# A change to a kernel

A Trainium2 kernel in Tile for eight cores. Each change is traced through the code before it is run; then its result is given, and at the end why.

## The inputs

From the reference program:

~~~python
kernel_name = 'mk_sandwich_d1_jaxref_r4_893377'
~~~

The reference program's inputs, by name, type and shape, before any split over the cores:

~~~text
L0_attn_x: bfloat16 [16, 512, 256]
L0_attn_qkv_w: bfloat16 [256, 768]
L0_attn_qkv_b: bfloat16 [768]
L0_attn_rq_w: bfloat16 [256, 64]
L0_attn_rq_b: bfloat16 [64]
L0_attn_rkv_w: bfloat16 [256, 128]
L0_attn_rkv_b: bfloat16 [128]
L0_attn_rout_w: bfloat16 [64, 256]
L0_attn_rout_b: bfloat16 [256]
L0_attn_out_w: bfloat16 [256, 256]
L0_attn_out_b: bfloat16 [256]
L0_attn_gl_w: bfloat16 [16, 1]
L0_attn_gr_w: bfloat16 [16, 1]
L0_ffn_gate_w: bfloat16 [8, 256]
L0_ffn_w_gate: bfloat16 [8, 256, 352]
L0_ffn_w_up: bfloat16 [8, 256, 352]
L0_ffn_w_down: bfloat16 [8, 352, 256]
L0_ffn_sw_gate: bfloat16 [256, 704]
L0_ffn_sw_up: bfloat16 [256, 704]
L0_ffn_sw_down: bfloat16 [704, 256]
~~~

## The kernel

This version passes the check below. Lines that stand in the diff are not repeated here, as marked.

~~~python
import concourse.bass as bass
import concourse.tile as tile
from concourse import mybir
BF = mybir.dt.bfloat16
F32 = mybir.dt.float32
I32 = mybir.dt.int32
U32 = mybir.dt.uint32
A = mybir.AluOpType
ACT = mybir.ActivationFunctionType
X = mybir.AxisListType.X
NT = 8
EPS = 1e-5
def input_shard_spec():
    return {"L0_attn_x": (("core_a", "core_b", "hbm"), None, None)}
def kernel(tc, ins, outs):
    nc = tc.nc
# ... lines 17 to 27 stand in the diff
        xin = ins["L0_attn_x"].rearrange("b (t p) d -> p (b t) d", p=128)
        nc.sync.dma_start(out=x[:, 0:4], in_=xin[:, 0:4])
        wqkv = sb.tile([128, 2, 768], BF, name="wqkv")
        nc.scalar.dma_start(out=wqkv[:], in_=ins["L0_attn_qkv_w"].rearrange("(k p) f -> p k f", p=128))
        nc.sync.dma_start(out=x[:, 4:8], in_=xin[:, 4:8])
        wrq = sb.tile([128, 2, 64], BF, name="wrq")
        nc.scalar.dma_start(out=wrq[:], in_=ins["L0_attn_rq_w"].rearrange("(k p) f -> p k f", p=128))
        wrkv = sb.tile([128, 2, 128], BF, name="wrkv")
        nc.scalar.dma_start(out=wrkv[:], in_=ins["L0_attn_rkv_w"].rearrange("(k p) f -> p k f", p=128))
        brow = sb.tile([1, 768 + 64 + 128 + 256 + 32], BF, name="brow")
        O_RQ, O_RKV, O_OUT, O_GL, O_GR = 768, 832, 960, 1216, 1232
        nc.sync.dma_start(out=brow[:, 0:768], in_=ins["L0_attn_qkv_b"].rearrange("(o f) -> o f", o=1))
        nc.sync.dma_start(out=brow[:, O_RQ:O_RQ + 64], in_=ins["L0_attn_rq_b"].rearrange("(o f) -> o f", o=1))
        nc.sync.dma_start(out=brow[:, O_RKV:O_RKV + 128], in_=ins["L0_attn_rkv_b"].rearrange("(o f) -> o f", o=1))
# ... lines 42 to 50 stand in the diff
        nc.scalar.dma_start(out=gw[:], in_=ins["L0_ffn_gate_w"][:, :])
# ... lines 52 to 69 stand in the diff
        V.memset(onesf[:], 1.0)
        ident = sb.tile([128, 128], BF, name="ident")
        G.affine_select(ident[:], ones[:, 0:128], pattern=[[1, 128]], compare_op=A.is_equal, fill=0.0, base=0, channel_multiplier=-1)
        identf = sb.tile([128, 128], F32, name="identf")
        G.affine_select(identf[:], onesf[:], pattern=[[1, 128]], compare_op=A.is_equal, fill=0.0, base=0, channel_multiplier=-1)
        big = sb.tile([128, 256], BF, name="big")
        V.memset(big[:], 3.0e38)
        mmask = sb.tile([128, 256], BF, name="mmask")
# ... lines 78 to 88 stand in the diff
        G.affine_select(z0[:], onec[:], pattern=[[0, 1]], compare_op=A.is_equal, fill=0.0, base=0, channel_multiplier=1)
        z8 = sb.tile([128, 1], F32, name="z8")
        G.affine_select(z8[:], onec[:], pattern=[[0, 1]], compare_op=A.is_ge, fill=0.0, base=-8, channel_multiplier=1)
        pc = sb.tile([128, 16], BF, name="pc")
        V.memset(pc[:], 0.125)
# ... lines 94 to 101 stand in the diff
        G.memset(wkp[:], 0.0)
        bpad = sb.tile([1, 2, 16, 32], BF, name="bpad")
        V.memset(bpad[:], 0.0)
        for j, wp in ((0, wqp), (1, wkp)):
            G.tensor_copy(wp[:, :, :, 0:16], wqkv[:, :, j * 256:(j + 1) * 256].rearrange("p k (h d) -> p k h d", d=16))
            V.tensor_copy(bpad[:, j, :, 0:16], brow[:, j * 256:(j + 1) * 256].rearrange("p (h d) -> p h d", d=16))
        pb = bankB()
        for j in range(8):
            T.matmul(pb[:, j:j + 1], lhsT=bpad[:].rearrange("p a h d -> p (a h d)")[:, j * 128:(j + 1) * 128], rhs=ones[0:1, 0:1], start=True, stop=True)
        bqk = sb.tile([128, 8], F32, name="bqk")
# ... lines 112 to 130 stand in the diff
        V.tensor_copy(glr[:], pb[:, 0:32])
        def ext(dst, src, n, off):
            sv = src.rearrange("p (h d) -> p h d", d=16)
            tmp = wk.tile([128, 16, 16], F32, name="exttmp")
            V.tensor_tensor(tmp[0:n], sv, glr[0:n, off:off + 16].unsqueeze(1).to_broadcast([n, 16, 16]), A.mult)
            red = wk.tile([128, 16], F32, name="extred")
            V.tensor_reduce(red[0:n], tmp[0:n], X, A.add)
            V.tensor_copy(dst[:, :, 16], red[0:n])
            V.tensor_copy(dst[:, :, 0:16], sv)
        wve = sb.tile([128, 2, 16, 17], BF, name="wve")
        for k in range(2):
# ... lines 142 to 149 stand in the diff
        gwT = sb.tile([128, 2, 8], F32, name="gwT")
        V.tensor_copy(gwT[:].rearrange("p k e -> p (k e)"), pbt[:, 0:16])
        mv1 = sb.tile([128, NT, 2], F32, name="mv1")
        rs1 = sb.tile([128, NT], F32, name="rs1")
# ... lines 154 to 175 stand in the diff
                V.bn_aggr(mv1[:, t], st[:])
            rstd(rs1[:, 4 * b:4 * b + 4], mv1[:, 4 * b:4 * b + 4, 1])
            for t in range(4 * b, 4 * b + 4):
                V.tensor_scalar(xn[:, t], x[:, t], mv1[:, t, 0:1], rs1[:, t:t + 1], A.subtract, A.mult)
            bs = slice(512 * b, 512 * b + 512)
            pt = bankB(BF)
            pp = bankB()
            for k in range(2):
                if k:
                    pt = bankB(BF)
                for i in range(4):
                    t = 4 * b + i
                    T.transpose(pt[:, i * 128:(i + 1) * 128], xn[:, t, k * 128:(k + 1) * 128], ident[:])
                    T.matmul(pp[:, k * 64 + i * 16:k * 64 + i * 16 + 16], lhsT=xn[:, t, k * 128:(k + 1) * 128], rhs=poolm[:], start=True, stop=True)
                S.copy(xnT[:, k, bs], pt[:, 0:512])
            V.tensor_copy(poolT[:, :, b * 64:(b + 1) * 64], pp[:, 0:128].rearrange("p (k l) -> p k l", k=2))
            for g in range(4):
                for j, (wp, dst) in enumerate(((wqp, qT), (wkp, kT))):
                    pq = bankB()
                    for k in range(2):
                        T.matmul(pq[:], lhsT=wp[:, k, 4 * g:4 * g + 4].rearrange("p h d -> p (h d)"), rhs=xnT[:, k, bs], start=(k == 0), stop=(k == 1))
                    bias = bqk[:, j * 4 + g:j * 4 + g + 1]
                    if j == 0:
                        S.activation(dst[:, g, bs], pq[:], ACT.Identity, bias=bias)
                    else:
                        V.tensor_scalar(dst[:, g, bs], pq[:], bias, None, A.add)
            for i in range(4):
                t = 4 * b + i
                pv = bankB()
                for k in range(2):
                    T.matmul(pv[:, 0:272], lhsT=xnT[:, k, t * 128:(t + 1) * 128], rhs=wve[:, k].rearrange("p h d -> p (h d)"), start=(k == 0), stop=False)
                T.matmul(pv[:, 0:272], lhsT=ones[0:1, 0:128], rhs=bve[:].rearrange("p h d -> p (h d)"), start=False, stop=True)
                S.copy(vx[:, t, :, 0:17], pv[:, 0:272].rearrange("p (h d) -> p h d", d=17))
            pr = bankB()
            for k in range(2):
                T.matmul(pr[:], lhsT=wrqp[:, k].rearrange("p h d -> p (h d)"), rhs=xnT[:, k, bs], start=(k == 0), stop=(k == 1))
            V.tensor_scalar(rqT[:, bs], pr[:], brqk[:, 0:1], None, A.add)
            pr = bankB()
            for k in range(2):
                T.matmul(pr[:, 0:64], lhsT=wrkp[:, k].rearrange("p h d -> p (h d)"), rhs=poolT[:, k, b * 64:(b + 1) * 64], start=(k == 0), stop=(k == 1))
# ... lines 216 to 252 stand in the diff
            V.reciprocal(sm[:], sm[:])
# ... lines 254 to 310 stand in the diff
                V.tensor_copy(sm, pv[:, :, 17])
            r = wk.tile([128, 16], F32, name="r")
            V.reciprocal(r[:], sm)
            z = wk.tile([128, 16], F32, name="z")
            V.tensor_tensor(z[:], pv[:, :, 16], r[:], A.mult)
            V.tensor_tensor(z[:], z[:], rem[:, :, 16], A.add)
            e = wk.tile([128, 16], F32, name="e")
            S.activation(e[:], z[:], ACT.Exp, scale=-1.0)
            gt = wk.tile([128, 16], F32, name="gt")
            V.tensor_scalar(gt[:], e[:], 1.0, None, A.add)
            V.reciprocal(gt[:], gt[:])
            og = wk.tile([128, 16], F32, name="og")
            V.tensor_scalar(og[:], gt[:], -1.0, 1.0, A.mult, A.add)
            V.tensor_tensor(r[:], r[:], gt[:], A.mult)
            t1 = wk.tile([128, 16, 16], BF, name="t1")
            V.tensor_tensor(t1[:], pv[:, :, 0:16], r[:].unsqueeze(2).to_broadcast([128, 16, 16]), A.mult)
            t2 = wk.tile([128, 16, 16], BF, name="t2")
            V.tensor_tensor(t2[:], rem[:, :, 0:16], og[:].unsqueeze(2).to_broadcast([128, 16, 16]), A.mult)
            mx = wk.tile([128, 256], BF, name="mixed")
            V.tensor_tensor(mx[:], t1[:].rearrange("p h d -> p (h d)"), t2[:].rearrange("p h d -> p (h d)"), A.add)
            pt = bankB(BF)
            for k in range(2):
                T.transpose(pt[:, k * 128:(k + 1) * 128], mx[:, k * 128:(k + 1) * 128], ident[:])
            mT = wk.tile([128, 2, 128], BF, name="mT")
            S.copy(mT[:].rearrange("p a q -> p (a q)"), pt[:, 0:256])
            pa = bankB()
# ... lines 337 to 342 stand in the diff
            V.bn_aggr(mv[:], st[:])
# ... lines 344 to 350 stand in the diff
            V.bn_aggr(mv2[:], st2[:])
            rs2 = wk.tile([128, 1], F32, name="rs", bufs=4)
# ... lines 353 to 358 stand in the diff
            xfT = wk.tile([128, 2, 128], F32, name="xfT")
            S.copy(xfT[:].rearrange("p a q -> p (a q)"), pf[:, 0:256])
            V.tensor_copy(xn2T[:, :, t * 128:(t + 1) * 128], pf[:, 0:256].rearrange("p (a q) -> p a q", a=2))
# ... lines 362 to 437 stand in the diff
            cc.wait_inc(recv, 16, acquire=[every[:]])
        of = outs[0].rearrange("b s d -> (b s) d")
        for r in range(8):
            nc.sync.dma_start(out=of[r * 1024:(r + 1) * 1024, :].rearrange("(t p) d -> p t d", p=128), in_=every[:, r])
~~~

## The check

Each version is built for the chip and then run in the instruction-level simulator with its race detector on. The run must end, and the outputs must be finite and agree with the reference within bounds. A version can fail by a data race, a semaphore race, a deadlock, NaN or inf, wrong values, a read of memory that it has not written, or a refusal by the build. The simulator fills memory that was never written with NaN and refuses most reads of bytes that still belong to an earlier tile. Tile gives a tile its slot at its first write; tiles of one tag take their slots in the order in which the code first writes them, while other ready work may be reordered; a deadlock over slots is found when the kernel is built. The race detector takes semaphore waits and drains, with what follows from them, as order. Queue order serves between TensorE's matmuls and transposes, except in the row-tile case below; on another engine it does not order a compute instruction's write after an earlier compute instruction's read, whatever the distance. It also counts as data races, when nothing orders them, two engines on one PSUM bank and 32-partition quadrant, reads included; two matmuls from different row tiles of one tiling mode into one bank and quadrant; and two Pool instructions in which different Q7 cores both read or both write the same 16 partitions, the cores being counted from each operand's start partition. A wait on an engine's compute instruction covers its earlier compute instructions. Most reads of SBUF or PSUM bytes last written under another tensor's name are refused, padding included.

## Change 1, to the kernel above

~~~diff
--- before.py
+++ after.py
@@ -17,11 +17,12 @@
     V, S, G, T = nc.vector, nc.scalar, nc.gpsimd, nc.tensor
     sb = tc.sbuf_pool(name="sb", bufs=1)
     wk = tc.sbuf_pool(name="wk", bufs=2)
-    psA = tc.psum_pool(name="psA", bufs=2)
-    psB = tc.psum_pool(name="psB", bufs=4)
-    with sb as sb, wk as wk, psA as psA, psB as psB:
+    psA = tc.psum_pool(name="psA", bufs=3)
+    psB = tc.psum_pool(name="psB", bufs=5)
+    dr = tc.tile_pool(name="dram", bufs=1, space=bass.MemoryType.DRAM)
+    with sb as sb, wk as wk, psA as psA, psB as psB, dr as dram:
         def bankA():
-            return psA.tile([128, 1024], F32, name="pA", tag="pA")
+            return psA.tile([128, 512], F32, name="pA", tag="pA")
         def bankB(dt=F32):
             return psB.tile([128, 512 if dt is F32 else 1024], dt, name="pB", tag="pB")
         x = sb.tile([128, NT, 256], BF, name="x")
@@ -42,9 +43,12 @@
         nc.sync.dma_start(out=brow[:, O_OUT:O_OUT + 256], in_=ins["L0_attn_out_b"].rearrange("(o f) -> o f", o=1))
         nc.sync.dma_start(out=brow[:, O_GL:O_GL + 16], in_=ins["L0_attn_gl_w"].rearrange("f o -> o f"))
         nc.sync.dma_start(out=brow[:, O_GR:O_GR + 16], in_=ins["L0_attn_gr_w"].rearrange("f o -> o f"))
-        wro = sb.tile([65, 256], BF, name="wro")
-        nc.scalar.dma_start(out=wro[0:64], in_=ins["L0_attn_rout_w"][:, :])
-        nc.scalar.dma_start(out=wro[64:65], in_=ins["L0_attn_rout_b"].rearrange("(o f) -> o f", o=1))
+        wro = sb.tile([128, 256], BF, name="wro")
+        V.memset(wro[:], 0.0)
+        for h in range(4):
+            nc.scalar.dma_start(out=wro[32 * h:32 * h + 16], in_=ins["L0_attn_rout_w"][16 * h:16 * h + 16, :])
+        brr = sb.tile([1, 256], BF, name="brr")
+        nc.scalar.dma_start(out=brr[:], in_=ins["L0_attn_rout_b"].rearrange("(o f) -> o f", o=1))
         wo = sb.tile([128, 2, 256], BF, name="wo")
         nc.scalar.dma_start(out=wo[:], in_=ins["L0_attn_out_w"].rearrange("(k p) f -> p k f", p=128))
         gw = sb.tile([8, 256], BF, name="gw")
@@ -52,18 +56,21 @@
         swg = sb.tile([128, 2, 704], BF, name="swg")
         swu = sb.tile([128, 2, 704], BF, name="swu")
         swd = sb.tile([128, 6, 256], BF, name="swd")
-        nc.sync.dma_start(out=swg[:], in_=ins["L0_ffn_sw_gate"].rearrange("(k p) f -> p k f", p=128))
-        nc.sync.dma_start(out=swu[:], in_=ins["L0_ffn_sw_up"].rearrange("(k p) f -> p k f", p=128))
-        nc.sync.dma_start(out=swd[:, 0:5], in_=ins["L0_ffn_sw_down"][0:640].rearrange("(k p) f -> p k f", p=128))
-        nc.sync.dma_start(out=swd[0:64, 5], in_=ins["L0_ffn_sw_down"][640:704])
         weg = sb.tile([128, 8, 2, 352], BF, name="weg")
         weu = sb.tile([128, 8, 2, 352], BF, name="weu")
         wed = sb.tile([128, 8, 3, 256], BF, name="wed")
-        for e in range(8):
-            nc.sync.dma_start(out=weg[:, e], in_=ins["L0_ffn_w_gate"][e].rearrange("(k p) f -> p k f", p=128))
-            nc.sync.dma_start(out=weu[:, e], in_=ins["L0_ffn_w_up"][e].rearrange("(k p) f -> p k f", p=128))
-            nc.sync.dma_start(out=wed[:, e, 0:2], in_=ins["L0_ffn_w_down"][e, 0:256].rearrange("(k p) f -> p k f", p=128))
-            nc.sync.dma_start(out=wed[0:96, e, 2], in_=ins["L0_ffn_w_down"][e, 256:352])
+        def load_ffn():
+            nc.sync.dma_start(out=swg[:], in_=ins["L0_ffn_sw_gate"].rearrange("(k p) f -> p k f", p=128))
+            nc.sync.dma_start(out=swu[:], in_=ins["L0_ffn_sw_up"].rearrange("(k p) f -> p k f", p=128))
+            nc.sync.dma_start(out=swd[:, 0:5], in_=ins["L0_ffn_sw_down"][0:640].rearrange("(k p) f -> p k f", p=128))
+            nc.sync.dma_start(out=swd[0:64, 5], in_=ins["L0_ffn_sw_down"][640:704])
+            nc.sync.dma_start(out=weg[:].rearrange("p e k f -> p (e k) f"), in_=ins["L0_ffn_w_gate"].rearrange("e (k p) f -> p (e k) f", p=128))
+            nc.sync.dma_start(out=weu[:].rearrange("p e k f -> p (e k) f"), in_=ins["L0_ffn_w_up"].rearrange("e (k p) f -> p (e k) f", p=128))
+            for j in range(2):
+                nc.sync.dma_start(out=wed[:, :, j], in_=ins["L0_ffn_w_down"][:, 128 * j:128 * j + 128].rearrange("e p f -> p e f"))
+            nc.sync.dma_start(out=wed[:, :, 2], in_=ins["L0_ffn_w_down"][:, 224:352].rearrange("e p f -> p e f"))
+            G.memset(wed[0:32, :, 2], 0.0)
+        load_ffn()
         ones = sb.tile([128, 512], BF, name="ones")
         V.memset(ones[:], 1.0)
         onesf = sb.tile([128, 128], F32, name="onesf")
@@ -78,11 +85,10 @@
         G.affine_select(mmask[:, 0:128], big[:, 0:128], pattern=[[1, 128]], compare_op=A.is_gt, fill=0.0, base=0, channel_multiplier=-1)
         G.affine_select(mmask[:, 128:256], big[:, 128:256], pattern=[[-1, 128]], compare_op=A.is_ge, fill=0.0, base=0, channel_multiplier=1)
         V.memset(mmask[0:1, 128:129], 0.0)
-        zf = sb.tile([128, 64], BF, name="zf")
+        zf = sb.tile([128, 16], BF, name="zf")
         V.memset(zf[:], 0.0)
-        lmask = sb.tile([128, 4, 64], BF, name="lmask")
-        for i in range(4):
-            G.affine_select(lmask[:, i], zf[:], pattern=[[-8, 64]], compare_op=A.is_ge, fill=-30000.0, base=128 * i - 8, channel_multiplier=1)
+        lmask = sb.tile([128, 16], BF, name="lmask")
+        G.affine_select(lmask[:], zf[:], pattern=[[-8, 16]], compare_op=A.is_ge, fill=-30000.0, base=-8, channel_multiplier=1)
         onec = sb.tile([128, 1], F32, name="onec")
         V.memset(onec[:], 1.0)
         z0 = sb.tile([128, 1], F32, name="z0")
@@ -94,8 +100,8 @@
         poolm = sb.tile([128, 16], BF, name="poolm")
         G.affine_select(poolm[:], pc[:], pattern=[[-8, 16]], compare_op=A.is_ge, fill=0.0, base=0, channel_multiplier=1)
         G.affine_select(poolm[:], poolm[:], pattern=[[8, 16]], compare_op=A.is_ge, fill=0.0, base=7, channel_multiplier=-1)
-        epsc = sb.tile([128, 1], F32, name="epsc")
-        V.memset(epsc[:], EPS)
+        mhalf = sb.tile([128, 8], F32, name="mhalf")
+        V.memset(mhalf[:], -0.5)
         wqp = sb.tile([128, 2, 16, 32], BF, name="wqp")
         wkp = sb.tile([128, 2, 16, 32], BF, name="wkp")
         G.memset(wqp[:], 0.0)
@@ -112,19 +118,23 @@
         V.tensor_copy(bqk[:], pb[:, 0:8])
         wrqp = sb.tile([128, 2, 4, 32], BF, name="wrqp")
         wrkp = sb.tile([128, 2, 4, 32], BF, name="wrkp")
-        brp = sb.tile([1, 2, 4, 32], BF, name="brp")
+        brp = sb.tile([1, 3, 4, 32], BF, name="brp")
         G.memset(wrqp[:], 0.0)
         G.memset(wrkp[:], 0.0)
         V.memset(brp[:], 0.0)
+        wrvp = sb.tile([128, 2, 4, 32], BF, name="wrvp")
+        G.memset(wrvp[:], 0.0)
+        G.tensor_copy(wrvp[:, :, :, 0:16], wrkv[:, :, 64:128].rearrange("p k (h d) -> p k h d", d=16))
         G.tensor_copy(wrqp[:, :, :, 0:16], wrq[:].rearrange("p k (h d) -> p k h d", d=16))
         G.tensor_copy(wrkp[:, :, :, 0:16], wrkv[:, :, 0:64].rearrange("p k (h d) -> p k h d", d=16))
         V.tensor_copy(brp[:, 0, :, 0:16], brow[:, O_RQ:O_RQ + 64].rearrange("p (h d) -> p h d", d=16))
         V.tensor_copy(brp[:, 1, :, 0:16], brow[:, O_RKV:O_RKV + 64].rearrange("p (h d) -> p h d", d=16))
+        V.tensor_copy(brp[:, 2, :, 0:16], brow[:, O_RKV + 64:O_RKV + 128].rearrange("p (h d) -> p h d", d=16))
         pb = bankB()
-        for j in range(2):
+        for j in range(3):
             T.matmul(pb[:, j:j + 1], lhsT=brp[:, j].rearrange("p h d -> p (h d)"), rhs=ones[0:1, 0:1], start=True, stop=True)
-        brqk = sb.tile([128, 2], F32, name="brqk")
-        V.tensor_copy(brqk[:], pb[:, 0:2])
+        brqk = sb.tile([128, 3], F32, name="brqk")
+        V.tensor_copy(brqk[:], pb[:, 0:3])
         pb = bankB()
         T.matmul(pb[:, 0:32], lhsT=ones[0:1, 0:128], rhs=brow[:, O_GL:O_GL + 32], start=True, stop=True)
         glr = sb.tile([128, 32], F32, name="glr")
@@ -142,8 +152,10 @@
             ext(wve[:, k], wqkv[:, k, 512:768], 128, 0)
         bve = sb.tile([1, 16, 17], BF, name="bve")
         ext(bve[:], brow[:, 512:768], 1, 0)
-        wroe = sb.tile([65, 16, 17], BF, name="wroe")
-        ext(wroe[:], wro[:], 65, 16)
+        wroe = sb.tile([128, 16, 17], BF, name="wroe")
+        ext(wroe[:], wro[:], 128, 16)
+        bre = sb.tile([1, 16, 17], BF, name="bre")
+        ext(bre[:], brr[:], 1, 16)
         pbt = bankB(BF)
         for k in range(2):
             T.transpose(pbt[:, k * 8:(k + 1) * 8], gw[:, k * 128:(k + 1) * 128], ident[0:8, 0:8])
@@ -154,22 +166,22 @@
         xn = sb.tile([128, NT, 256], BF, name="xn", tag="xnm")
         xnT = sb.tile([128, 2, 1024], BF, name="xnT")
         qT = sb.tile([128, 4, 1024], BF, name="qT", tag="qy")
-        kT = sb.tile([128, 4, 1024], BF, name="kT")
+        kT = sb.tile([128, 4, 1024], BF, name="kT", tag="ky")
         vx = sb.tile([128, NT, 16, 18], BF, name="vx")
         V.memset(vx[:, :, :, 17:18], 1.0)
         rqT = sb.tile([128, 1024], BF, name="rqT")
         poolT = sb.tile([128, 2, 128], BF, name="poolT")
         rkbd = sb.tile([128, 2, 4, 64], BF, name="rkbd")
         G.memset(rkbd[:], 0.0)
-        rvT = sb.tile([64, 2, 64], BF, name="rvT")
-        rvbd = sb.tile([128, 2, 2, 4, 16], BF, name="rvbd")
+        rvbd = sb.tile([128, 2, 4, 64], BF, name="rvbd")
         G.memset(rvbd[:], 0.0)
+        rvo = sb.tile([128, 2, 2, 272], BF, name="rvo")
         def rstd(out, var):
+            n = var.shape[-1]
             tmp = wk.tile([128, 8], F32, name="lnv", bufs=4)
-            n = var.shape[-1]
-            S.activation(tmp[:, 0:n], var, ACT.Ln, bias=epsc[:])
-            S.activation(out, tmp[:, 0:n], ACT.Exp, scale=-0.5)
-        for b in range(2):
+            G.tensor_scalar(tmp[:, 0:n], var, EPS, None, A.add)
+            G.tensor_tensor(out, tmp[:, 0:n], mhalf[:, 0:n], A.pow)
+        def stage_a(b):
             for t in range(4 * b, 4 * b + 4):
                 st = wk.tile([128, 6], F32, name="st", bufs=4)
                 V.bn_stats(st[:], x[:, t])
@@ -216,37 +228,33 @@
             for h in range(4):
                 V.tensor_scalar(rkbd[32 * h:32 * h + 32, b, h], pr[32 * h:32 * h + 32, 0:64], brqk[32 * h:32 * h + 32, 1:2], None, A.add)
             pr = bankB()
-            for hh in range(2):
-                for k in range(2):
-                    T.matmul(pr[64 * hh:64 * hh + 64, 0:64], lhsT=poolT[:, k, b * 64:(b + 1) * 64], rhs=wrkv[:, k, 64:128], start=(k == 0), stop=False)
-                T.matmul(pr[64 * hh:64 * hh + 64, 0:64], lhsT=ones[0:1, 0:64], rhs=brow[:, O_RKV + 64:O_RKV + 128], start=False, stop=True)
-            for hh in range(2):
-                V.tensor_copy(rvbd[64 * hh:64 * hh + 64, b, 0, hh], pr[64 * hh:64 * hh + 64, hh * 16:hh * 16 + 16])
-                V.tensor_copy(rvbd[64 * hh:64 * hh + 64, b, 1, 2 + hh], pr[64 * hh:64 * hh + 64, 32 + hh * 16:32 + hh * 16 + 16])
+            for k in range(2):
+                T.matmul(pr[:, 0:64], lhsT=wrvp[:, k].rearrange("p h d -> p (h d)"), rhs=poolT[:, k, b * 64:(b + 1) * 64], start=(k == 0), stop=(k == 1))
+            for h in range(4):
+                V.tensor_scalar(rvbd[32 * h:32 * h + 32, b, h], pr[32 * h:32 * h + 32, 0:64], brqk[32 * h:32 * h + 32, 2:3], None, A.add)
+            for j in range(2):
+                pr = bankB()
+                T.matmul(pr[:, 0:272], lhsT=rvbd[:, b, 2 * j:2 * j + 2].rearrange("p h l -> p (h l)"), rhs=wroe[:].rearrange("p h d -> p (h d)"), start=True, stop=True)
+                S.copy(rvo[:, b, j], pr[:, 0:272])
         sums = sb.tile([128, NT, 16], F32, name="sums")
         x2 = sb.tile([128, NT, 256], F32, name="x2")
         c1 = sb.tile([128, NT], F32, name="c1")
         xn2T = sb.tile([128, 2, 1024], BF, name="xn2T")
-        comb = sb.tile([128, NT, 8], F32, name="comb")
-        iota8 = sb.tile([128, 8], F32, name="iota8")
-        G.iota(iota8[:], pattern=[[1, 8]], base=0, channel_multiplier=0, allow_small_or_imprecise_dtypes=True)
-        loT = [sb.tile([65, 128], BF, name=f"loT{i}") for i in range(2)]
-        for i in range(2):
-            V.memset(loT[i][64:65], 1.0)
-        def remote_out(t):
+        lgs = sb.tile([128, NT, 8], F32, name="lgs")
+        xrow = sb.tile([128, NT, 2, 260], BF, name="xrow")
+        PT = sb.tile([128, 4, 16, 256], BF, name="PT", tag="big32")
+        def latent(t):
             b, i = divmod(t, 4)
             nl = 16 * (i + 1)
             ps = bankB()
             psv = ps[:, 0:4 * nl].rearrange("p (h l) -> p h l", h=4)
             T.matmul(psv, lhsT=rqT[:, t * 128:(t + 1) * 128], rhs=rkbd[:, b, :, 0:nl], start=True, stop=False)
-            T.matmul(psv, lhsT=ident[:], rhs=lmask[:, i, 0:nl].unsqueeze(1).to_broadcast([128, 4, nl]), start=False, stop=True)
+            T.matmul(psv[:, :, nl - 16:nl], lhsT=ident[:], rhs=lmask[:].unsqueeze(1).to_broadcast([128, 4, 16]), start=False, stop=True)
             mx = wk.tile([128, 4], F32, name="lmx")
             V.tensor_reduce(mx[:], psv, X, A.max)
             dl = wk.tile([128, 4, 64], F32, name="ldl")
             V.tensor_tensor(dl[:, :, 0:nl], psv, mx[:].unsqueeze(2).to_broadcast([128, 4, nl]), A.subtract)
             pl = wk.tile([128, 4, 64], BF, name="lp")
-            if nl < 64:
-                G.memset(pl[:, :, nl:64], 0.0)
             S.activation(pl[:, :, 0:nl], dl[:, :, 0:nl], ACT.Exp, scale=0.25)
             sm = wk.tile([128, 4], F32, name="lsm")
             V.tensor_reduce(sm[:], pl[:, :, 0:nl], X, A.add)
@@ -254,57 +262,51 @@
             if i == 0:
                 V.tensor_scalar(sm[:], sm[:], z8[:], None, A.mult)
             pn = wk.tile([128, 4, 64], BF, name="lpn")
-            V.tensor_tensor(pn[:], pl[:], sm[:].unsqueeze(2).to_broadcast([128, 4, 64]), A.mult)
+            if nl < 64:
+                G.memset(pn[:, :, nl:64], 0.0)
+            V.tensor_tensor(pn[:, :, 0:nl], pl[:, :, 0:nl], sm[:].unsqueeze(2).to_broadcast([128, 4, nl]), A.mult)
             pt = bankB(BF)
             for j in range(2):
                 T.transpose(pt[:, j * 128:(j + 1) * 128], pn[:, 2 * j:2 * j + 2].rearrange("p h l -> p (h l)"), ident[:])
             pT = wk.tile([128, 2, 128], BF, name="lpT")
             S.copy(pT[:].rearrange("p a q -> p (a q)"), pt[:, 0:256])
-            po = bankB()
+            pr = bankB()
             for j in range(2):
-                T.matmul(po[0:64, 0:128], lhsT=rvbd[:, b, j].rearrange("p h d -> p (h d)"), rhs=pT[:, j], start=(j == 0), stop=(j == 1))
-            lt = loT[t % 2]
-            S.copy(lt[0:64], po[0:64, 0:128])
-            pr = bankB()
-            T.matmul(pr[:, 0:272], lhsT=lt[:], rhs=wroe[:].rearrange("p h d -> p (h d)"), start=True, stop=True)
-            rem = wk.tile([128, 16, 17], F32, name="rem")
-            S.copy(rem[:].rearrange("p h d -> p (h d)"), pr[:, 0:272])
-            return rem
-        PT = [sb.tile([128, 16, 256], BF, name=f"PT{i}") for i in range(3)]
+                T.matmul(pr[:, 0:272], lhsT=pT[:, j], rhs=rvo[:, b, j], start=(j == 0), stop=False)
+            T.matmul(pr[:, 0:272], lhsT=ones[0:1, 0:128], rhs=bre[:].rearrange("p h d -> p (h d)"), start=False, stop=True)
+            return pr[:, 0:272].rearrange("p (h d) -> p h d", d=17)
         def scores(t):
             b, i = divmod(t, 4)
             w = 256 if i < 3 else 128
-            dst = PT[t % 3]
-            for u in range(4):
-                hp, gp = divmod(u, 2)
-                ps = bankA()
-                for hb in range(2):
-                    hh = hp * 2 + hb
+            for gp in range(2):
+                for hh in range(4):
+                    ps = bankA()
+                    rows = slice(32 * hh, 32 * hh + 32)
                     for gi in range(2):
-                        g = gp * 2 + gi
-                        o = hb * 512 + gi * 256
-                        T.matmul(ps[:, o:o + w], lhsT=kT[32 * hh:32 * hh + 32, g, t * 128:(t + 1) * 128], rhs=qT[32 * hh:32 * hh + 32, g, t * 128:t * 128 + w], start=True, stop=True)
-                d = dst[:, u * 4:u * 4 + 4, 0:w]
-                S.activation(d, ps[:].rearrange("p (s q) -> p s q", s=4)[:, :, 0:w], ACT.Exp, scale=0.25)
-                V.tensor_tensor(d, d, mmask[:, 0:w].unsqueeze(1).to_broadcast([128, 4, w]), A.min)
-        def slot(h):
-            g, hh = divmod(h, 4)
-            hp, hb = divmod(hh, 2)
-            gp, gi = divmod(g, 2)
-            return (hp * 2 + gp) * 4 + hb * 2 + gi
+                        T.matmul(ps[:, gi * 256:gi * 256 + w], lhsT=kT[rows, gp * 2 + gi, t * 128:(t + 1) * 128], rhs=qT[rows, gp * 2 + gi, t * 128:t * 128 + w], start=True, stop=True)
+                    so = gp * 8 + hh * 2
+                    d = PT[:, t % 4, so:so + 2, 0:w]
+                    S.activation(d, ps[:].rearrange("p (s q) -> p s q", s=2)[:, :, 0:w], ACT.Exp, scale=0.25)
+                    if hh == 3 or (hh == 1 and gp == 1):
+                        V.tensor_tensor(d, d, mmask[:, 0:w].unsqueeze(1).to_broadcast([128, 2, w]), A.min)
+                    else:
+                        G.affine_select(d[:, :, 0:128], d[:, :, 0:128], pattern=[[0, 2], [1, 128]], compare_op=A.is_gt, fill=0.0, base=0, channel_multiplier=-1)
+                        if w == 256:
+                            G.affine_select(d[:, :, 128:256], d[:, :, 128:256], pattern=[[0, 2], [-1, 128]], compare_op=A.is_ge, fill=0.0, base=0, channel_multiplier=1)
+                            G.memset(d[0:1, :, 128:129], 0.0)
         def local_pv(t):
             b, i = divmod(t, 4)
             pv = bankB()
             for h in range(16):
                 o = pv[:, h * 18:(h + 1) * 18]
-                s = slot(h)
+                g, hh = divmod(h, 4)
+                s = 8 * (g // 2) + 2 * hh + g % 2
                 if i > 0:
-                    T.matmul(o, lhsT=PT[(t - 1) % 3][:, s, 128:256], rhs=vx[:, t - 1, h], start=True, stop=False)
-                T.matmul(o, lhsT=PT[t % 3][:, s, 0:128], rhs=vx[:, t, h], start=(i == 0), stop=True)
+                    T.matmul(o, lhsT=PT[:, (t - 1) % 4, s, 128:256], rhs=vx[:, t - 1, h], start=True, stop=False)
+                T.matmul(o, lhsT=PT[:, t % 4, s, 0:128], rhs=vx[:, t, h], start=(i == 0), stop=True)
             return pv[:, 0:288].rearrange("p (h d) -> p h d", d=18)
-        def post(t, pv, rem):
+        def mix(t, pv, rem, sm):
             b, i = divmod(t, 4)
-            sm = sums[:, t]
             if i == 0:
                 V.tensor_scalar(sm, pv[:, :, 17], z0[:], None, A.add)
             else:
@@ -337,6 +339,8 @@
             for k in range(2):
                 T.matmul(pa[:, 0:256], lhsT=mT[:, k], rhs=wo[:, k], start=(k == 0), stop=False)
             T.matmul(pa[:, 0:256], lhsT=ones[0:1, 0:128], rhs=brow[:, O_OUT:O_OUT + 256], start=False, stop=True)
+            return pa
+        def norm1(t, pa):
             st = wk.tile([128, 6], F32, name="st", bufs=4)
             mv = wk.tile([128, 2], F32, name="mv", bufs=4)
             V.bn_stats(st[:], pa[:, 0:256])
@@ -344,7 +348,8 @@
             rs = wk.tile([128, 1], F32, name="rs", bufs=4)
             rstd(rs[:], mv[:, 1:2])
             V.scalar_tensor_tensor(x2[:, t], pa[:, 0:256], rs[:], x[:, t], A.mult, A.add)
-            V.scalar_tensor_tensor(c1[:, t:t + 1], mv[:, 0:1], -1.0, rs[:], A.mult, A.mult)
+            G.tensor_tensor(c1[:, t:t + 1], mv[:, 0:1], rs[:], A.mult)
+        def norm2(t):
             st2 = wk.tile([128, 6], F32, name="st", bufs=4)
             mv2 = wk.tile([128, 2], F32, name="mv", bufs=4)
             V.bn_stats(st2[:], x2[:, t])
@@ -353,6 +358,8 @@
             rstd(rs2[:], mv2[:, 1:2])
             xf = wk.tile([128, 256], F32, name="xf")
             V.tensor_scalar(xf[:], x2[:, t], mv2[:, 0:1], rs2[:], A.subtract, A.mult)
+            for c in range(2):
+                G.tensor_copy(xrow[:, t, c, 0:256], xf[:])
             pf = bankB()
             for k in range(2):
                 T.transpose(pf[:, k * 128:(k + 1) * 128], xf[:, k * 128:(k + 1) * 128], identf[:])
@@ -362,76 +369,256 @@
             pl = bankB()
             for k in range(2):
                 T.matmul(pl[:, 0:8], lhsT=xfT[:, k], rhs=gwT[:, k], start=(k == 0), stop=(k == 1))
-            lg = wk.tile([128, 8], F32, name="lg")
-            V.tensor_copy(lg[:], pl[:, 0:8])
-            m8 = wk.tile([128, 8], F32, name="m8")
-            i8 = wk.tile([128, 8], U32, name="i8")
-            V.max(m8[:], lg[:])
-            V.max_index(i8[:], m8[:], lg[:])
-            i8f = wk.tile([128, 2], F32, name="i8f")
-            V.tensor_copy(i8f[:], i8[:, 0:2])
-            nm = wk.tile([128, 1], F32, name="nm")
-            V.tensor_scalar(nm[:], m8[:, 0:1], -1.0, None, A.mult)
-            ex = wk.tile([128, 8], F32, name="ex")
-            zz = wk.tile([128, 1], F32, name="zz")
-            S.activation(ex[:], m8[:], ACT.Exp, bias=nm[:], accum_out=zz[:])
-            den = wk.tile([128, 1], F32, name="den")
-            V.tensor_tensor(den[:], ex[:, 0:1], ex[:, 1:2], A.add)
+            V.tensor_copy(lgs[:, t], pl[:, 0:8])
+        NB = 23
+        iota8 = sb.tile([128, 8], F32, name="iota8")
+        G.iota(iota8[:], pattern=[[1, 8]], base=0, channel_multiplier=0, allow_small_or_imprecise_dtypes=True)
+        e1024 = sb.tile([128, 8], F32, name="e1024")
+        G.iota(e1024[:], pattern=[[1024, 8]], base=0, channel_multiplier=0, allow_small_or_imprecise_dtypes=True)
+        thr = sb.tile([128, 8, 8], F32, name="thr")
+        G.iota(thr[:], pattern=[[0, 8], [128, 8]], base=0, channel_multiplier=0, allow_small_or_imprecise_dtypes=True)
+        bio = sb.tile([128, NB], F32, name="bio")
+        G.iota(bio[:], pattern=[[1, NB]], base=0, channel_multiplier=0, allow_small_or_imprecise_dtypes=True)
+        prow = sb.tile([128, 1], F32, name="prow")
+        G.iota(prow[:], pattern=[[0, 1]], base=0, channel_multiplier=1, allow_small_or_imprecise_dtypes=True)
+        for t in range(NT):
+            for c in range(2):
+                G.iota(xrow[:, t, c, 256:258].bitcast(U32), pattern=[[0, 1]], base=1024 * c + 128 * t, channel_multiplier=1)
+        ustr = sb.tile([128, 128], BF, name="ustr")
+        G.affine_select(ustr[:], ones[:, 0:128], pattern=[[1, 128]], compare_op=A.is_gt, fill=0.0, base=0, channel_multiplier=-1)
+        M = sb.tile([128, NT, 8], BF, name="M")
+        pos = sb.tile([128, NT, 2], U32, name="pos")
+        xbuf = dram.tile([8192, 260], BF, name="xbuf")
+        ybuf = dram.tile([2048, 256], BF, name="ybuf")
+        scat = []
+        def route(ts):
+            n = len(ts)
+            t0 = ts[0]
+            tt = slice(t0, t0 + n)
+            m8 = wk.tile([128, n, 8], F32, name="m8")
+            i8 = wk.tile([128, n, 8], U32, name="i8")
+            for j in range(n):
+                V.max(m8[:, j], lgs[:, t0 + j])
+                V.max_index(i8[:, j], m8[:, j], lgs[:, t0 + j])
+            i8f = wk.tile([128, n, 2], F32, name="i8f")
+            V.tensor_copy(i8f[:], i8[:, :, 0:2])
+            M1 = wk.tile([128, n, 8], F32, name="M1")
+            M2 = wk.tile([128, n, 8], F32, name="M2")
+            ib = iota8[:].unsqueeze(1).to_broadcast([128, n, 8])
+            V.tensor_tensor(M1[:], ib, i8f[:, :, 0:1].to_broadcast([128, n, 8]), A.is_equal)
+            V.tensor_tensor(M2[:], ib, i8f[:, :, 1:2].to_broadcast([128, n, 8]), A.is_equal)
+            V.tensor_tensor(M[:, tt], M1[:], M2[:], A.add)
+            pr = bankB()
+            for j, t in enumerate(ts):
+                o = pr[:, j * 8:j * 8 + 8]
+                for u in range(t):
+                    T.matmul(o, lhsT=ones[:, 0:128], rhs=M[:, u], start=(u == 0), stop=False)
+                T.matmul(o, lhsT=ustr[:], rhs=M[:, t], start=(t == 0), stop=True)
+            R = wk.tile([128, n, 8], F32, name="R")
+            V.tensor_tensor(R[:], pr[:, 0:8 * n].rearrange("p (t e) -> p t e", e=8), e1024[:].unsqueeze(1).to_broadcast([128, n, 8]), A.add)
+            V.tensor_tensor(M1[:], M1[:], R[:], A.mult)
+            V.tensor_tensor(M2[:], M2[:], R[:], A.mult)
+            pf_ = wk.tile([128, n, 2], F32, name="posf")
+            V.tensor_reduce(pf_[:, :, 0], M1[:], X, A.add)
+            V.tensor_reduce(pf_[:, :, 1], M2[:], X, A.add)
+            V.tensor_copy(pos[:, tt], pf_[:])
+            ex = wk.tile([128, n, 8], F32, name="ex")
+            V.tensor_tensor(ex[:], m8[:], m8[:, :, 0:1].to_broadcast([128, n, 8]), A.subtract)
+            S.activation(ex[:], ex[:], ACT.Exp)
+            zz = wk.tile([128, n], F32, name="zz")
+            V.tensor_reduce(zz[:], ex[:], X, A.add)
+            den = wk.tile([128, n], F32, name="den")
+            V.tensor_tensor(den[:], ex[:, :, 0], ex[:, :, 1], A.add)
             V.scalar_tensor_tensor(den[:], zz[:], 1e-20, den[:], A.mult, A.add)
             V.reciprocal(den[:], den[:])
-            cw = wk.tile([128, 2], F32, name="cw")
-            V.tensor_scalar(cw[:], ex[:, 0:2], den[:], 2.5, A.mult, A.mult)
-            m1 = wk.tile([128, 8], F32, name="m1")
-            V.tensor_scalar(m1[:], iota8[:], i8f[:, 0:1], cw[:, 0:1], A.is_equal, A.mult)
-            m2 = wk.tile([128, 8], F32, name="m2")
-            V.tensor_scalar(m2[:], iota8[:], i8f[:, 1:2], cw[:, 1:2], A.is_equal, A.mult)
-            V.tensor_tensor(comb[:, t], m1[:], m2[:], A.add)
+            for c in range(2):
+                V.scalar_tensor_tensor(xrow[:, tt, c, 258:260].bitcast(F32).rearrange("p t o -> p (t o)"), ex[:, :, c], 2.5, den[:], A.mult, A.mult)
+        def dispatch(t):
+            for c in range(2):
+                ins_ = G.indirect_dma_start(out=xbuf[:], out_offset=bass.IndirectOffsetOnAxis(ap=pos[:, t, c:c + 1], axis=0), in_=xrow[:, t, c], in_offset=None)
+                for o in scat:
+                    tc.declare_no_dep(ins_.ins, o.ins, reason="rows of different assignments are different rows")
+                scat.append(ins_)
+        def slow_attention():
+            mask2 = wk.tile([128, 256], BF, name="mask2", bufs=1)
+            zz = wk.tile([128, 256], BF, name="zz2", bufs=1)
+            V.memset(zz[:], 0.0)
+            G.affine_select(mask2[:, 0:128], zz[:, 0:128], pattern=[[1, 128]], compare_op=A.is_ge, fill=-3.0e38, base=0, channel_multiplier=-1)
+            V.memset(mask2[:, 0:1], -3.0e38)
+            G.affine_select(mask2[:, 128:256], zz[:, 128:256], pattern=[[-1, 128]], compare_op=A.is_gt, fill=-3.0e38, base=0, channel_multiplier=1)
+            for t in range(NT):
+                b, i = divmod(t, 4)
+                w = 256 if i else 128
+                lo = 0 if i else 128
+                pv = bankB()
+                for h in range(16):
+                    g, hh = divmod(h, 4)
+                    rows = slice(32 * hh, 32 * hh + 32)
+                    ps = bankA()
+                    T.matmul(ps[:, 0:w], lhsT=qT[rows, g, t * 128:(t + 1) * 128], rhs=kT[rows, g, (t + 1) * 128 - w:(t + 1) * 128], start=True, stop=True)
+                    sc = wk.tile([128, 256], F32, name="ssc")
+                    V.tensor_tensor(sc[:, 0:w], ps[:, 0:w], mask2[:, lo:256], A.add)
+                    mx = wk.tile([128, 1], F32, name="smx")
+                    V.tensor_reduce(mx[:], sc[:, 0:w], X, A.max)
+                    V.tensor_scalar(sc[:, 0:w], sc[:, 0:w], mx[:], None, A.subtract)
+                    pe = wk.tile([128, 256], BF, name="spe")
+                    S.activation(pe[:, 0:w], sc[:, 0:w], ACT.Exp, scale=0.25)
+                    if i == 0:
+                        V.memset(pe[0:1, 0:w], 0.0)
+                    pt = bankB(BF)
+                    for j in range(w // 128):
+                        T.transpose(pt[:, j * 128:(j + 1) * 128], pe[:, j * 128:(j + 1) * 128], ident[:])
+                    pT = wk.tile([128, 256], BF, name="spT")
+                    V.tensor_copy(pT[:, 0:w], pt[:, 0:w])
+                    for j in range(w // 128):
+                        T.matmul(pv[:, h * 18:(h + 1) * 18], lhsT=pT[:, j * 128:(j + 1) * 128], rhs=vx[:, t - w // 128 + 1 + j, h], start=(j == 0), stop=(j == w // 128 - 1))
+                sm = wk.tile([128, 16], F32, name="ssm")
+                pa = mix(t, pv[:, 0:288].rearrange("p (h d) -> p h d", d=18), latent(t), sm[:])
+                norm1(t, pa)
+                norm2(t)
+            route([0, 1, 2, 3])
+            route([4, 5, 6, 7])
+        stage_a(0)
+        stage_a(1)
+        rems, pas = {}, {}
+        for s in range(NT + 3):
+            t = s - 3
+            if 0 <= t:
+                norm2(t)
+            t = s - 2
+            if 0 <= t < NT:
+                norm1(t, pas.pop(t))
+            t = s - 1
+            if 0 <= t < NT:
+                pas[t] = mix(t, local_pv(t), rems.pop(t), sums[:, t])
+            if s < NT:
+                scores(s)
+                rems[s] = latent(s)
+            if s == 6:
+                route([0, 1, 2, 3])
+        route([4, 5, 6, 7])
+        mxs = wk.tile([128, 2], F32, name="mxs")
+        flat = sums[:].rearrange("p t h -> p (t h)")
+        V.tensor_reduce(mxs[:, 0:1], flat, X, A.max)
+        V.tensor_reduce(mxs[:, 1:2], flat, X, A.min)
+        bad = wk.tile([128, 2], F32, name="bad")
+        V.tensor_scalar(bad[:, 0:1], mxs[:, 0:1], 1e30, None, A.is_gt)
+        V.tensor_scalar(bad[:, 1:2], mxs[:, 1:2], 1e-30, None, A.is_lt)
+        badb = wk.tile([128, 1], BF, name="badb")
+        V.tensor_tensor(badb[:], bad[:, 0:1], bad[:, 1:2], A.add)
+        pb = bankB()
+        T.matmul(pb[0:1, 0:1], lhsT=badb[:], rhs=ones[:, 0:1], start=True, stop=True)
+        badi = sb.tile([1, 1], I32, name="badi")
+        V.tensor_copy(badi[:], pb[0:1, 0:1])
+        flag = nc.values_load(badi[0:1, 0:1], min_val=0, max_val=256)
+        with tc.If(flag > 0):
+            slow_attention()
         for t in range(NT):
-            scores(t)
-            rem = remote_out(t)
-            pv = local_pv(t)
-            post(t, pv, rem)
-        y = sb.tile([128, NT, 256], F32, name="y", tag="qy")
-        for e in range(-1, 8):
-            nf = 6 if e < 0 else 3
-            F = 704 if e < 0 else 352
-            for b in range(2):
-                bs = slice(512 * b, 512 * b + 512)
-                hs = wk.tile([128, 6, 512], BF, name="hs")
-                for f in range(nf):
-                    n = min(128, F - f * 128)
-                    ps = bankA()
-                    for j in range(2):
-                        for k in range(2):
-                            w = ((swg, swu)[j][:, k, f * 128:f * 128 + n] if e < 0 else (weg, weu)[j][:, e, k, f * 128:f * 128 + n])
-                            T.matmul(ps[0:n, j * 512:(j + 1) * 512], lhsT=w, rhs=xn2T[:, k, bs], start=(k == 0), stop=(k == 1))
-                    sg = wk.tile([128, 512], BF, name="sg")
-                    S.activation(sg[0:n], ps[0:n, 0:512], ACT.Silu)
-                    V.tensor_tensor(hs[0:n, f], sg[0:n], ps[0:n, 512:1024], A.mult)
-                for i in range(4):
-                    t = 4 * b + i
-                    po = bankB()
-                    for f in range(nf):
-                        n = min(128, F - f * 128)
-                        T.matmul(po[:, 0:256], lhsT=hs[0:n, f, i * 128:(i + 1) * 128], rhs=(swd[0:n, f] if e < 0 else wed[0:n, e, f]), start=(f == 0), stop=(f == nf - 1))
-                    if e < 0:
-                        S.copy(y[:, t], po[:, 0:256])
-                    else:
-                        V.scalar_tensor_tensor(y[:, t], po[:, 0:256], comb[:, t, e:e + 1], y[:, t], A.mult, A.add)
+            dispatch(t)
+        pc_ = bankB()
+        for t in range(NT):
+            T.matmul(pc_[:, 0:8], lhsT=ones[:, 0:128], rhs=M[:, t], start=(t == 0), stop=(t == NT - 1))
+        cnt = sb.tile([128, 8], F32, name="cnt")
+        V.tensor_copy(cnt[:], pc_[:, 0:8])
+        g8 = wk.tile([128, 8, 8], F32, name="g8")
+        V.tensor_tensor(g8[:], cnt[:].unsqueeze(2).to_broadcast([128, 8, 8]), thr[:], A.is_gt)
+        nbk = wk.tile([128, 8], F32, name="nbk")
+        V.tensor_reduce(nbk[:], g8[:], X, A.add)
+        inc = wk.tile([128, 8], F32, name="inc")
+        V.tensor_tensor_scan(inc[:], onesf[:, 0:8], nbk[:], 0.0, A.mult, A.add)
+        ge = wk.tile([128, NB, 8], F32, name="ge")
+        V.tensor_tensor(ge[:], bio[:].unsqueeze(2).to_broadcast([128, NB, 8]), inc[:].unsqueeze(1).to_broadcast([128, NB, 8]), A.is_ge)
+        eb = wk.tile([128, NB], F32, name="eb")
+        V.tensor_reduce(eb[:], ge[:], X, A.add)
+        V.tensor_tensor(ge[:], ge[:], nbk[:].unsqueeze(1).to_broadcast([128, NB, 8]), A.mult)
+        jb = wk.tile([128, NB], F32, name="jb")
+        V.tensor_reduce(jb[:], ge[:], X, A.add)
+        V.tensor_tensor(jb[:], bio[:], jb[:], A.subtract)
+        V.tensor_tensor(ge[:], iota8[:].unsqueeze(1).to_broadcast([128, NB, 8]), eb[:].unsqueeze(2).to_broadcast([128, NB, 8]), A.is_equal)
+        V.tensor_tensor(ge[:], ge[:], cnt[:].unsqueeze(1).to_broadcast([128, NB, 8]), A.mult)
+        nr = wk.tile([128, NB], F32, name="nr")
+        V.tensor_reduce(nr[:], ge[:], X, A.add)
+        V.scalar_tensor_tensor(nr[:], jb[:], -128.0, nr[:], A.mult, A.add)
+        oob = sb.tile([128, NB], F32, name="oob")
+        V.tensor_scalar(oob[:], nr[:], prow[:], 1.0e6, A.is_le, A.mult)
+        tab = sb.tile([1, 2, 24], I32, name="tab")
+        V.memset(tab[:], 0)
+        V.tensor_scalar(eb[:], eb[:], 7.0, None, A.min)
+        V.tensor_scalar(jb[:], jb[:], 7.0, 128.0, A.min, A.mult)
+        V.tensor_copy(tab[:, 0, 0:NB], eb[0:1])
+        V.scalar_tensor_tensor(tab[:, 1, 0:NB], eb[0:1], 1024.0, jb[0:1], A.mult, A.add)
+        ysh = sb.tile([128, NT, 256], F32, name="ysh", tag="qy")
+        for b in range(2):
+            bs = slice(512 * b, 512 * b + 512)
+            hs = wk.tile([128, 6, 512], BF, name="hs", bufs=1)
+            for f in range(6):
+                n = min(128, 704 - f * 128)
+                pg, pu = bankA(), bankA()
+                for w, pp in ((swg, pg), (swu, pu)):
+                    for k in range(2):
+                        T.matmul(pp[0:n], lhsT=w[:, k, f * 128:f * 128 + n], rhs=xn2T[:, k, bs], start=(k == 0), stop=(k == 1))
+                sg = wk.tile([128, 512], BF, name="sg")
+                S.activation(sg[0:n], pg[0:n], ACT.Silu)
+                V.tensor_tensor(hs[0:n, f], sg[0:n], pu[0:n], A.mult)
+            for i in range(4):
+                t = 4 * b + i
+                po = bankB()
+                for f in range(6):
+                    n = min(128, 704 - f * 128)
+                    T.matmul(po[:, 0:256], lhsT=hs[0:n, f, i * 128:(i + 1) * 128], rhs=swd[0:n, f], start=(f == 0), stop=(f == 5))
+                S.copy(ysh[:, t], po[:, 0:256])
+        _, ev = nc.values_load_multi_w_load_instructions(tab[0:1, 0, 0:NB], engines=[mybir.EngineType.PE], min_val=0, max_val=7, skip_runtime_bounds_check_because="clamped to 0..7 when the table is built")
+        _, rv = nc.values_load_multi_w_load_instructions(tab[0:1, 1, 0:NB], engines=[mybir.EngineType.SP], min_val=0, max_val=8064, skip_runtime_bounds_check_because="expert <= 7 and block <= 7 are clamped when the table is built")
+        yscat = []
+        for blk in range(NB):
+            xg = wk.tile([128, 260], BF, name="xg", bufs=4)
+            nc.sync.dma_start(out=xg[:], in_=xbuf[bass.ds(rv[blk], 128), :])
+            di = wk.tile([128, 1], U32, name="di", bufs=4)
+            V.tensor_tensor(di[:], xg[:, 256:258].bitcast(U32), oob[:, blk:blk + 1], A.max)
+            pt = bankB(BF)
+            for k in range(2):
+                T.transpose(pt[:, k * 128:(k + 1) * 128], xg[:, k * 128:(k + 1) * 128], ident[:])
+            xgT = wk.tile([128, 2, 128], BF, name="xgT")
+            V.tensor_copy(xgT[:].rearrange("p a q -> p (a q)"), pt[:, 0:256])
+            e = ev[blk]
+            pg, pu = bankA(), bankA()
+            for w, pp in ((weg, pg), (weu, pu)):
+                for f in range(3):
+                    fo = (0, 128, 224)[f]
+                    for k in range(2):
+                        T.matmul(pp[:, f * 128:(f + 1) * 128], lhsT=w[:, bass.ds(e, 1), k, fo:fo + 128].rearrange("p a f -> p (a f)"), rhs=xgT[:, k], start=(k == 0), stop=(k == 1))
+            sg = wk.tile([128, 384], BF, name="sge")
+            S.activation(sg[:], pg[:, 0:384], ACT.Silu)
+            hh = wk.tile([128, 3, 128], BF, name="hh")
+            V.tensor_tensor(hh[:].rearrange("p f q -> p (f q)"), sg[:], pu[:, 0:384], A.mult)
+            po = bankB()
+            for f in range(3):
+                T.matmul(po[:, 0:256], lhsT=hh[:, f], rhs=wed[:, bass.ds(e, 1), f, :].rearrange("p a f -> p (a f)"), start=(f == 0), stop=(f == 2))
+            yo = wk.tile([128, 256], BF, name="yo", bufs=4)
+            S.activation(yo[:], po[:, 0:256], ACT.Copy, scale=xg[:, 258:260].bitcast(F32))
+            ins_ = G.indirect_dma_start(out=ybuf[:], out_offset=bass.IndirectOffsetOnAxis(ap=di[:], axis=0), in_=yo[:], in_offset=None, bounds_check=2047, oob_is_err=False)
+            for o in yscat:
+                tc.declare_no_dep(ins_.ins, o.ins, reason="rows of different assignments are different rows")
+            yscat.append(ins_)
         mine = sb.tile([128, NT, 256], BF, name="mine", tag="xnm")
-        every = sb.tile([128, 8, NT, 256], BF, name="every")
+        every = sb.tile([128, 8, NT, 256], BF, name="every", tag="big32")
         mv3 = sb.tile([128, NT, 2], F32, name="mv3")
+        rs3 = sb.tile([128, NT], F32, name="rs3")
+        y2 = sb.tile([128, 2, NT, 256], BF, name="y2", tag="ky")
+        for c in range(2):
+            nc.sync.dma_start(out=y2[:, c], in_=ybuf[c * 1024:(c + 1) * 1024, :].rearrange("(t p) d -> p t d", p=128))
         for t in range(NT):
             st = wk.tile([128, 6], F32, name="st", bufs=4)
-            V.bn_stats(st[:], y[:, t])
+            V.tensor_tensor(y2[:, 0, t], y2[:, 0, t], y2[:, 1, t], A.add)
+            V.tensor_tensor(ysh[:, t], y2[:, 0, t], ysh[:, t], A.add)
+            V.bn_stats(st[:], ysh[:, t])
             V.bn_aggr(mv3[:, t], st[:])
-        rs3 = sb.tile([128, NT], F32, name="rs3")
         rstd(rs3[:], mv3[:, :, 1])
         for t in range(NT):
             cc_ = wk.tile([128, 1], F32, name="cc_")
-            V.scalar_tensor_tensor(cc_[:], mv3[:, t, 0:1], rs3[:, t:t + 1], c1[:, t:t + 1], A.mult, A.subtract)
-            V.tensor_scalar(y[:, t], y[:, t], rs3[:, t:t + 1], cc_[:], A.mult, A.subtract)
-            V.tensor_tensor(mine[:, t], y[:, t], x2[:, t], A.add)
+            V.scalar_tensor_tensor(cc_[:], mv3[:, t, 0:1], rs3[:, t:t + 1], c1[:, t:t + 1], A.mult, A.add)
+            V.tensor_scalar(ysh[:, t], ysh[:, t], rs3[:, t:t + 1], cc_[:], A.mult, A.subtract)
+            V.tensor_tensor(mine[:, t], ysh[:, t], x2[:, t], A.add)
         with tc.collective(replica_groups=[list(range(8))], shared_outs=[every[:]], sems=1) as cc:
             (recv,) = cc.sems
             cc.remote_dma_broadcast_einops(every[:].rearrange("p r t d -> p r (t d)"), mine[:].rearrange("p t d -> p (t d)"), remote_sem=recv, repeat="R p f -> S p R f")
~~~

### Trace

1. The hunks, in order.
- Pools: psA goes to 3 buffers of 2 KiB, psB to 5; a DRAM pool is added.
- `wro` becomes 128 rows, each head on its own quadrant; `brr` is new.
- FFN loads are merged; `wed[:, :, 2]` takes rows 224:352 and a Pool memset clears 32 rows.
- `lmask` shrinks to 16 columns; `mhalf` replaces `epsc`.
- `wrvp`, `brp`, `brqk`, `wroe` and `bre` are widened or new; `rvbd` changes shape and `rvo` is new; `rstd` moves to Pool.
- `latent`, `scores`, `local_pv`, `mix`, `norm1` and `norm2` form a skewed pipeline; PT has 4 slots in tag `big32`.
- Routing (`route`, `dispatch`), a conditional `slow_attention`, a block table, 23 expert blocks with dynamic slices, and `xbuf`/`ybuf` in DRAM are new.
- Tail: `y2` takes tag `ky`, `ysh` takes `qy`, `every` takes `big32`; `c1` changes sign.

2. PSUM space: `[128, 512]` F32 is 2 KiB, one bank. 3 + 5 = 8 banks of 8.

3. Can psB's five slots deadlock? At a middle trip s=4: `norm2(1)` uses pf, pl; `norm1(2)` ends the old pa; `mix(3)` has the held rem, then pv, pt, pa: four at most. `latent(4)` then has pa, ps, pt, pr: four. At s=6 `route` adds one bank beside pa and rem. At the first trip only `latent` runs; at s=10 only `norm2(7)`. Five slots suffice in written order. In the expert loop psA holds pg and pu, with one spare.

4. Do different row tiles share a bank in `scores`? `ps = bankA()` sits inside `for hh`, so both gi matmuls of one bank use `rows = slice(32 * hh, 32 * hh + 32)`. That is one row tile per bank. Slot for h=7: g=1, hh=3, s = 0+6+1 = 7; the writer has gp=0, hh=3, so=6, gi=1, also 7. Reader and writer agree.

5. Masks: the first `affine_select` keeps q > k, as `mmask[:, 0:128]` does; the second keeps k >= q, and `G.memset(d[0:1, :, 128:129], 0.0)` repeats the memset of mmask. All start at partition 0, so the Q7 cores match. Pool touches only SBUF here.

6. Shortened lmask: with l = 16i + l', the old value 128i + p - 8 - 8l becomes p - 8 - 8l', which is the new base and pattern. For l <= 16i - 1 the old value was at least p >= 0, so nothing is lost. The second matmul adds on columns that the first wrote with start=True.

7. `rvo`: `rvbd[32h.., b, h]` times `wroe` rows 32h..32h+15 gives row (h, l). Padding rows are zero through `V.memset(wro[:], 0.0)` and the zero columns of `wrvp`. In `latent`, `pn` beyond nl is zeroed by Pool and the rest is written by V, so all transposed bytes are written. At i=0 `rvo` for l >= 16 is finite because both `stage_a` calls are complete. `rem` now lies in PSUM; in `mix` its partners z and og are in SBUF, so each V instruction has one PSUM tensor.

8. `rstd` on Pool: (var + EPS) to -0.5, SBUF only, on the same partitions. The tail uses `mv3*rs3 + c1` with positive c1, equal to the old subtraction of the negated one.

9. Merged FFN: f=2 covers 224..351, and rows 224..255 are already in f=1. `G.memset(wed[0:32, :, 2], 0.0)` clears exactly that overlap after the DMA, an overlap that Tile orders. The sum is exact.

10. Routing. At s=6 `norm2(3)` has just filled `lgs[:, 3]`, so `route([0, 1, 2, 3])` reads written rows; the second call follows `norm2(7)`. Rank: for t=0 only `ustr`; for t=5 ones times M[0..4] plus `ustr`. Groups in the bank close before the next start. `pos = 1024e + rank` is below 8192 and exact in fp32. Destinations differ, so removing scatter-to-scatter dependences does not make two writes meet.

11. Is NB enough? Total 2048 assignments over 8 experts gives at most 16 + 7 = 23 blocks. For a spare block eb=8, no expert matches, the count is 0, and `oob` is 1e6 for every row. The clamped address is at most 7·1024 + 7·128 = 8064, and 8064 + 128 = 8192 stays inside `xbuf`.

12. Does the read of `xbuf` touch rows nobody scattered? `in_=xbuf[bass.ds(rv[blk], 128), :]` reads 128 rows, yet an expert with, say, 250 rows writes only 122 of its second block. Nothing printed initialises `xbuf`. Those rows are NaN fill, and spare blocks may consist wholly of such rows. This is the serious suspicion.

13. Follow a slack row p. The transpose puts it in column p of `xgT` if the transpose moves data; the Trainium skill says that transposes write the input dtype uncast and never add for 2-byte elements. As the moving operand, column p affects only column p of pg and pu; hh column p then affects only row p of po and yo. `scale=xg[:, 258:260]` is per row too. So NaN remains in row p.

14. Row p's index is `max(bits, oob)` with oob = 1e6, hence out of range for 0x7fc07fc0-like bits; `bounds_check=2047, oob_is_err=False` drops it. All-ones bits would round to 2^32 in the fp32 ALU, where the conversion back is not settled by the page; this remains a risk. Otherwise `ybuf` receives only the 2048 valid rows, each once: index 1024c + token.

15. Does the check object to NaN that is carried and dropped, or to the DMA of unwritten DRAM? The rule as worded could. The code treats those rows explicitly as garbage and masks them on row granularity, so values are safe; whether the read itself is refused for a DRAM scratch tile cannot be settled from the lines. This is the main danger.

16. Ordering of the gather after all 16 scatters: `declare_no_dep` names only scatter pairs, so the read's dependence on each one is not waived. The same holds for `y2` after 23 scatters.

17. Slot reuse: `ky`, `qy` and `big32` are reused after `kT`, `qT` and PT are last read, the conditional block included. `every` is written remotely under `shared_outs`, whose entry handshake belongs to the collective.

18. SBUF: named tiles come to about 160 KiB with PT at 32 KiB; wk adds about 42 KiB with hs at one buffer. This is below 208 KiB by more than 5 KiB.

19. Conditional: the flag stays 0 for ordinary sums; row 0 gets `z0`. The slow path uses the same banks within limits.

20. Weighing: no race, cycle, width or value fault was found. The riskiest access is the 128-row read of partly unwritten `xbuf`; its effect is closed by `A.max` with `oob` and by `bounds_check=2047`. If the version fails, that read is met first, as an unwritten read or as NaN on the way. The forecast is a pass, with that reservation.

Verdict before the run: it passes the check (chance of passing: 62 in 100).

### Result

The version produced NaN or inf.

~~~text
concourse.bass_interp.WorkerFailure: Worker process crashed during simulation: 1 (exit code 1), 2 (exit code 1), 3 (exit code 1), 4 (exit code 1), 5 (exit code 1), 6 (exit code 1), 7 (exit code 1), 8 (exit code 1)
Worker 1 raised bass_rust.NonfiniteError: xrow_289 has 3 nan elements, 0.009014423076923078%
(The other workers' errors are in this exception's `raised`, and on stderr.)
~~~

## Trying a fix

Worker 1 reports 3 NaN elements in `xrow_289`, 0.009014423076923078%, so 33280 elements were read: 128 x 260, one `xrow[:, t, c]`, the source of a scatter in `dispatch`. Columns 0:256 are features, 256:258 a U32 row number below 2048, 258:260 the fp32 weight that `route` writes. Read as BF, the low half of a finite weight is arbitrary bits and can have the NaN pattern; a NaN feature row would normally spoil 256 elements. The new BF-typed scatter sets it off. Raw records must travel as U32, in the gather into `xg` too. Step 12 names the next fault: the gathered slack rows of `xbuf` are never written. Integer transport alone would not remove that fault, so `xbuf` is filled with zeros before the scatters.

~~~diff
--- before.py
+++ after.py
@@ -389,5 +389,9 @@
         M = sb.tile([128, NT, 8], BF, name="M")
         pos = sb.tile([128, NT, 2], U32, name="pos")
-        xbuf = dram.tile([8192, 260], BF, name="xbuf")
+        xbuf = dram.tile([8192, 130], U32, name="xbuf")
+        zx = sb.tile([128, 8, 130], U32, name="zx")
+        V.memset(zx[:], 0)
+        for e in range(8):
+            nc.sync.dma_start(out=xbuf[e * 1024:(e + 1) * 1024, :].rearrange("(t p) d -> p t d", p=128), in_=zx[:])
         ybuf = dram.tile([2048, 256], BF, name="ybuf")
         scat = []
@@ -436,5 +440,5 @@
         def dispatch(t):
             for c in range(2):
-                ins_ = G.indirect_dma_start(out=xbuf[:], out_offset=bass.IndirectOffsetOnAxis(ap=pos[:, t, c:c + 1], axis=0), in_=xrow[:, t, c], in_offset=None)
+                ins_ = G.indirect_dma_start(out=xbuf[:], out_offset=bass.IndirectOffsetOnAxis(ap=pos[:, t, c:c + 1], axis=0), in_=xrow[:, t, c].bitcast(U32), in_offset=None)
                 for o in scat:
                     tc.declare_no_dep(ins_.ins, o.ins, reason="rows of different assignments are different rows")
@@ -573,5 +577,5 @@
         for blk in range(NB):
             xg = wk.tile([128, 260], BF, name="xg", bufs=4)
-            nc.sync.dma_start(out=xg[:], in_=xbuf[bass.ds(rv[blk], 128), :])
+            nc.sync.dma_start(out=xg[:].bitcast(U32), in_=xbuf[bass.ds(rv[blk], 128), :])
             di = wk.tile([128, 1], U32, name="di", bufs=4)
             V.tensor_tensor(di[:], xg[:, 256:258].bitcast(U32), oob[:, blk:blk + 1], A.max)
~~~

Each record keeps its 520 bytes, and only its DMA type changes. Slack rows become zero features with zero weight; `oob` still drops them. `zx` costs 4160 bytes per partition, which the estimated space of step 18 allows. The eight fills cover all 8192 rows and precede the scatters in program order; the waived scatter pairs do not name them. The remaining risks are the ordering of the fills against later scatters and a fault in the expert loop, which has not yet been exercised. A pass is more likely than not. Chance of passing: 75 in 100.

The patched version passed the check.

The patched version passes, so no report like the first remains and no further fault shows; it was not run on a chip. The U32 views move the same bytes and quiet the reported read. The `zx` fill changes the program: all 8192 rows of `xbuf` are defined before the gathers, at the price of eight DMAs and 4160 bytes per partition. That slack rows would have failed next was not run alone.

## Why change 1 failed

The rule, which the message and the pass bear out: where the check tests an operand that is read for finiteness, it tests it in the dtype through which it is read. Before the change no float tile carried packed bits, and every weight row read had been loaded. The second rule comes from the check: memory never written holds NaN, so a row that is gathered has to be filled first.

On a chip only the checker objects to the reported NaN: the Trainium skill calls the default DMA op a memcpy, and the weight is read back as F32 whole.

The trace in hindsight. No step visited the `.bitcast(F32)` write of the weight in `route` together with `in_=xrow[:, t, c]`. Step 10 took `dispatch` only for its destinations and did not look at the payload, although the declaration, the bitcast and the full-row read are all printed.

Step 15 did ask whether carried NaN would be refused, but only for `xbuf`. Step 20 therefore named the wrong first failure: the scatter comes before that read.

Step 12 rightly found that rows of `xbuf` are read without having been written, and the patched version fills them through `zx`. Whether the check would have refused them was not run alone. Step 13 let the confinement to row p rest on the condition that the transpose moves data, and then concluded without it; that a transpose writes its dtype uncast does not by itself show that a NaN times a zero of the identity stays out of other columns. Step 18 gave space totals without listing the tiles behind them.

To carry over. Where a change packs fp32 or integer bits into a float tile by `bitcast`, check each instruction, DMAs included, that reads those bytes under the tile's own dtype: in this check such halves can count as NaN. Move packed rows under an integer type, and initialise rows of a scatter buffer that are read but may not be written.
